# A change to a kernel

A Trainium2 kernel in raw Bass. Each change is traced through the code before it is run; then its result is given, and at the end why.

## The inputs

From the reference program:

~~~python
kernel_name = 'mk_flamingo_gated_d2_seqx_r4_ec4d10'
~~~

The reference program's inputs, by name, type and shape:

~~~text
x: float32 [4, 1024, 256]
ctx_1024: float32 [4, 77, 256]
mask_BxSxS2_bk0: bool [4, 1024, 77]
mask_1x1xSxS2_bk0: bool [1, 1, 1024, 77]
g_xattn: float32 [2]
g_ffn: float32 [2]
L0_xattn_Wq: float32 [256, 256]
L0_xattn_Wk: float32 [256, 256]
L0_xattn_Wv: float32 [256, 256]
L0_ffn_A: float32 [6, 100, 16]
L0_ffn_B: float32 [6, 16, 256]
L0_ffn_w_gate: float32 [256, 6]
L0_ffn_wt_w: float32 [256, 256]
L0_ffn_wt_b: float32 [256]
L0_ffn_wd_w: float32 [256, 256]
L0_ffn_wd_b: float32 [256]
L0_ffn_scale: float32 [1]
L1_xattn_Wv: float32 [16, 16]
L1_xattn_Wk: float32 [16, 16]
L1_xattn_Wq: float32 [16, 16]
L1_xattn_Wo: float32 [256, 256]
L1_xattn_bo: float32 [256]
L1_ffn_g_info: float32 [12, 2, 256]
L1_ffn_W_qkv: float32 [256, 768]
L1_ffn_W_proj: float32 [256, 256]
L1_ffn_b_proj: float32 [256]
~~~

## The kernel

This version passes the check below. Parts that the changes do not touch are left out, as marked.

~~~python
from contextlib import ExitStack
import numpy as np
import concourse.bass as bass
from concourse import mybir
F32 = mybir.dt.float32
BF16 = mybir.dt.bfloat16
U8 = mybir.dt.uint8
ALU = mybir.AluOpType
ACT = mybir.ActivationFunctionType
AX = mybir.AxisListType.X
B, S, C = 4, 1024, 256
KX = 77
H, D = 16, 16
E, L, R = 6, 100, 16
REG = 5
P = 128
T = B * S
NT = T // P
NC = T // 512
TB = S // P
UNITS = B * 4
BIG = 2.0 ** 66
LN_EPS = 1e-5
TINY = float(np.finfo(np.float32).eps)
Q_ORDER, K_ORDER = (0, 0, 0, 1, 1, 2), (0, 1, 2, 0, 1, 0)
SR = 96
NEG_ROW, POS_ROW, MAX_ROW = 96, 97, 98
def build_program(nc, ins, out):
    ctx = ExitStack()
    with ctx:
        def sb(name, shape, dt=F32):
            return ctx.enter_context(nc.sbuf_tensor(name, shape, dt))
        def sem(name):
            return ctx.enter_context(nc.semaphore(name))
        X = sb("X", [P, NT, C])
# ... lines 36 to 39 left out
        XNT = R1[:, :].rearrange("p (j t) -> p j t", j=2)
        XN = sb("XN", [P, 2, 4, C])
# ... lines 42 to 44 left out
        mhalf = sb("mhalf", [P, NT])
        identF = sb("identF", [P, P])
        identB = sb("identB", [P, P], BF16)
        gates = sb("gates", [P, 4])
        small = sb("small", [P, 640])
        ps = ctx.enter_context(nc.psum_tensor("ps", [P, 4096], F32))
        def bank(i, n=1):
            return ps[:, 512 * i:512 * (i + n)]
        W = sb("W", [P, 4608])
        at = [0]
        def w(n):
            at[0] += n
            assert at[0] <= 4608
            return W[:, at[0] - n:at[0]]
        def w2(n):
            return w(2 * n).rearrange("p (j n) -> p j n", j=2)
# ... lines 61 to 67 left out
        def wa(a, n, j=None):
            v = wA[:, a:a + n]
            return v if j is None else v.rearrange("p (j n) -> p j n", j=j)
# ... lines 71 to 73 left out
        BW = sb("BW", [P, C])
# ... lines 75 to 84 left out
        s_x = [sem(f"x_loaded{b}") for b in range(B)]
# ... lines 86 to 95 left out
        s_xn = sem("chunk_normalised")
        s_tr = sem("chunk_transposed")
# ... lines 98 to 120 left out
        s_x1 = sem("x1_added")
# ... lines 122 to 124 left out
        OHT = R4[0:98, 0:2048].bitcast(BF16)
# ... lines 126 to 128 left out
        comb = R3f.rearrange("p (i c) -> p i c", i=NT)
        zfix = R4[:, 2048:4096].rearrange("p (u n) -> p u n", u=2)
# ... lines 131 to 142 left out
        s_xg = sem("gated_ln_added")
# ... lines 144 to 160 left out
        s_dl = sem("delta_product")
        s_de = sem("delta_exp")
        s_z1 = sem("zero_found")
        s_z2 = sem("zero_replaced")
        s_ln = sem("combined_log")
        s_x2 = sem("x2_added")
        XP = nc.dram_tensor("x_parts", (3, C, T), BF16).ap()
        KXP = nc.dram_tensor("ctx_key_parts", (3, C, B * KX), BF16).ap()
        K1s = R2f[0:SR, 0:2464].bitcast(BF16).rearrange("p (h n) -> p h n", h=H)
        V1a = R2f[0:KX, 2464:4512].rearrange("p (b h d) -> p b h d", b=B, h=H)
# ... lines 171 to 173 left out
        HS = R2f[0:4, 5434:5588].bitcast(BF16).rearrange("p (j n) -> p j n", j=4)
# ... lines 175 to 180 left out
        PB = R3f[:, 4096:7168].bitcast(BF16).rearrange("p (u a j n) -> p u a j n", u=2, a=3, j=2)
# ... lines 182 to 198 left out
        s_v1m = sem("ctx_values_preset")
# ... lines 200 to 220 left out
        s_xb = sem("bias_added")
        s_onT = sem("heads_transposed")
        s_onc = sem("heads_copied")
        s_wo = sem("projected")
        s_x3 = sem("x3_added")
        STACK_DMAS = 6
        QP = nc.dram_tensor("q_parts", (3, B * C, S), BF16).ap()
        KP = nc.dram_tensor("k_parts", (3, B * C, S), BF16).ap()
        MR = nc.dram_tensor("max_rows", (2, 16, P), BF16).ap()
        CR = nc.dram_tensor("class_rows", (4, B, 4, S), BF16).ap()
        KT = R2[:, :].rearrange("p (j t) -> p j t", j=2)
# ... lines 232 to 237 left out
        QST = [v.bitcast(BF16).rearrange("p (j n) -> p j n", j=4)
               for v in (R4[:, 0:2048], R2[:, 0:2048], R2[:, 4096:6144])]
        KST = [v.bitcast(BF16).rearrange("p (j n) -> p j n", j=4)
               for v in (R4[:, 2048:4096], R2[:, 2048:4096], R2[:, 6144:8192])]
        VST = [R5[:, 1024 * n:1024 * n + 1024].rearrange("p (k j d) -> p k j d", k=TB, j=4) for n in range(3)]
        regn = R5[0:REG, 3072:4096].rearrange("p (b c) -> p b c", b=B)
        PR = W[:, 0:4096].rearrange("p (u j n) -> p u j n", u=2, j=4)
# ... lines 245 to 252 left out
        rn2 = W[:, 2816:3328]
# ... lines 254 to 264 left out
        QR = sm2[:, 240:280].rearrange("p (j b r) -> p j b r", j=2, b=B)
# ... lines 266 to 281 left out
        MX = sm2[:, 728:760].rearrange("p (u q j) -> p u q j", u=2, q=4)
# ... lines 283 to 289 left out
        s_c2 = sem("class_constants")
# ... lines 291 to 304 left out
        s_kl = sem("k_part_l")
        s_qw = sem("q_parts_written")
        s_kw2 = sem("k_parts_written")
        s_qrr = sem("register_queries_kept")
        s_sim = sem("sim_products")
        s_sc2 = sem("sim_chain")
        s_rp = sem("norms_inverted")
        s_mmt = sem("extremes_transposed")
        s_mmb = sem("extremes_broadcast")
        s_clt = sem("classes_transposed")
# ... lines 315 to 342 left out
        SIM_READ, CLS_DONE = 2, 23
        STACK2_DMAS = 14
        PLAN = [[("tile", n)] for n in range(30)] + [[], []] + [[("tile", 30), ("tile", 31), ("out", 1)]]
# ... lines 346 to 348 left out
        PLAN_LAST = [[] for _ in range(32)] + [[("out", 1)]]
# ... lines 350 to 352 left out
        TURNS = sum(len(x) for x in PLAN)
        flat, flat_last = sum(PLAN, []), sum(PLAN_LAST, [])
        ROWS1, ROWS0, ROWS1_LAST = flat.index(("rows", 1)), flat.index(("rows", 0)), flat_last.index(("rows", 1))
        def ln_chunk_buf(c):
            return XN[:, c % 2]
        @block.sync
        def _(sp):
            for b in range(B):
                sp.dma_start(X[:, TB * b:TB * b + TB, :],
                             ins["x"][b].rearrange("(i p) c -> p i c", p=P)).then_inc(s_x[b], 16)
            for dst, src in ((ctxT, ins["ctxT"]), (wk0, ins["wk0T"]), (wq0, ins["wq0"]), (wv0, ins["wv0T"])):
                sp.dma_start(dst, src.rearrange("(j p) n -> p j n", p=P)).then_inc(s_w0, 16)
            for b in range(B):
                sp.dma_start(M0[:, b, :], ins["mask0T"][b]).then_inc(s_m0, 16)
            for i, n in enumerate(("g_xattn", "g_ffn")):
                sp.dma_start(graw[:, 2 * i:2 * i + 2],
                             ins[n].rearrange("(a n) -> a n", a=1).to_broadcast([P, 2])).then_inc(s_g, 16)
            sp.dma_start(wg, ins["w_gate"].rearrange("(j p) n -> p j n", p=P)).then_inc(s_wf, 16)
            sp.dma_start(ballT, ins["ballT"].rearrange("(j p) n -> p j n", p=P)).then_inc(s_wf, 16)
# ... lines 372 to 396 left out
            def write_parts(n, dst):
                sp.wait_ge(s_pl, n + 1)
                sp.dma_start(dst, PB[:, n % 2]).then_inc(s_pw[n % 2], 16)
            def load_x_stack(u):
                b, hg = u // 4, u % 4
                if u >= 3:
                    sp.wait_ge(s_sc, 8 * (u - 2))
                for n, p in enumerate(Q_ORDER):
                    sp.dma_start(Xs[u % 3][16 * n:16 * n + 16],
                                 XP[p, 64 * hg:64 * hg + 64, S * b:S * b + S]
                                 .rearrange("(j d) t -> d j t", d=D)).then_inc(s_xs[u % 3], 16)
# ... lines 408 to 440 left out
            def load_stacks(u, j):
                for dst, parts, order in ((QST[j], QP, Q_ORDER), (KST[j], KP, K_ORDER)):
                    for n, a in enumerate(order):
                        src = parts[a].rearrange("(u j d) t -> u d j t", u=UNITS, d=D)
                        sp.dma_start(dst[16 * n:16 * n + 16], src[u]).then_inc(s_stk[j], 16)
                for dst, k in ((QST[j], 0), (KST[j], 2)):
                    sp.dma_start(dst[NEG_ROW:POS_ROW + 1],
                                 CRu[k:k + 2].rearrange("k u t -> u k t")[u].unsqueeze(1)
                                 .to_broadcast([2, 4, S])).then_inc(s_stk[j], 16)
            def store_row(j, half, filled, stored):
                sp.wait_ge(s_tfree, filled)
                sp.dma_start(MR[half], mro[:, half, :]).then_inc(s_mrw[half], 16)
                sp.wait_ge(s_mrw[half], 16 * stored + 16)
                sp.dma_start(QST[j][MAX_ROW:MAX_ROW + 1, :, 512 * half:512 * half + 512],
                             MR[half].rearrange("(h q) n -> h (q n)", h=4).unsqueeze(0)).then_inc(s_row[half], 16)
# ... lines 456 to 463 left out
            def body_sp(u, j, last=False, load=True):
                base = 2 + TURNS0 + TURNS * u + 1
                store_row(j, 1, base + (ROWS1_LAST if last else ROWS1), u)
                if not last:
                    store_row((j + 1) % 3, 0, base + ROWS0, u + 1)
                if load:
                    sp.wait_ge(s_pv2, 2 + 16 * (u + 1))
                    load_stacks(u + 3, j)
# ... lines 472 to 478 left out
            for c in range(NC):
                sp.wait_ge(s_x3, NC + c + 1)
                sp.dma_start(out[c // 2].rearrange("(i p) c -> p i c", p=P)[:, 4 * (c % 2):4 * (c % 2) + 4, :],
                             X[:, 4 * c:4 * c + 4, :]).then_inc(s_out, 16)
            sp.wait_ge(s_out, 16 * NC)
        @block.gpsimd
        def _(pool):
            pool.memset(identF[:, :], 0.0).then_inc(s_const, 1)
            pool.memset(blk[:, :], 1.0).then_inc(s_const, 1)
            pool.memset(mhalf[:, :], -0.5).then_inc(s_const, 1)
            pool.memset(masked, 1e-9 * 16.0).then_inc(s_const, 1)
            pool.wait_ge(s_const, 4)
# ... lines 491 to 497 left out
            pool.affine_select(out=blk[:, :], in_=blk[:, :], compare_op=ALU.is_ge, fill=0.0,
                               base=15, pattern=[[16, 8]], channel_multiplier=-1).then_inc(s_const, 1)
            def ln_rstd(k):
                for b in range(B):
                    v = slice(TB * b, TB * b + TB)
                    pool.wait_ge(s_ag, B * k + b + 1)
                    pool.tensor_scalar(rstd[:, v], mv[:, v, 1], LN_EPS, None, ALU.add).then_inc(s_rs, 1)
                    pool.wait_ge(s_rs, 2 * (B * k + b) + 1)
                    pool.tensor_tensor(rstd[:, v], rstd[:, v], mhalf[:, v], ALU.pow).then_inc(s_rs, 1)
            ln_rstd(0)
            pool.memset(A1x[0:L, :], 1.0).then_inc(s_fc, 1)
            pool.wait_ge(s_fc, 1)
            pool.memset(A1x[0:1, 0:97], 0.0).then_inc(s_fc, 1)
            for e in range(E):
                pool.memset(wtie[:, e:e + 1], float(E - e)).then_inc(s_fc, 1)
            ln_rstd(1)
            for c in range(NC):
                v = comb[:, 4 * c:4 * c + 4, :]
                pool.wait_ge(s_de, c + 1)
                if c >= 2:
                    pool.wait_ge(s_z2, c - 1)
                pool.tensor_scalar(zfix[:, c % 2].rearrange("p (i n) -> p i n", i=4), v, 0.0, TINY,
                                   ALU.is_equal, ALU.mult).then_inc(s_z1, 1)
                pool.wait_ge(s_z1, c + 1)
                pool.tensor_tensor(v, v, zfix[:, c % 2].rearrange("p (i n) -> p i n", i=4), ALU.add).then_inc(s_z2, 1)
            ln_rstd(2)
            pool.wait_ge(s_dl, NC)
            pool.memset(V1a, 0.0).then_inc(s_v1m, 1)
            pool.wait_ge(s_v1m, 1)
            pool.memset(V1a[:, :, :, D:D + 1], 1.0).then_inc(s_v1m, 1)
            pool.wait_ge(s_w1, 16 * 28)
            pool.wait_ge(s_gt, 1)
            pool.tensor_scalar(bo1[:, :], bo1[:, :], gates[:, 1:2], None, ALU.mult).then_inc(s_gb, 1)
            pool.wait_ge(s_gb, 1)
            def last_parts(k, n0):
                for c in range(NC):
                    n = n0 + c
                    pool.wait_ge(s_pm, n + 1)
                    pool.tensor_tensor(PB[:, n % 2, 2], xres[:, n % 2], PB[:, n % 2, 1],
                                       ALU.subtract).then_inc(s_pl, 1)
            last_parts(2, 0)
            for b in range(B):
                pool.wait_ge(s_xn, NC * 2 + 2 * b + 2)
                xs = X[:, TB * b:TB * b + TB, :]
                pool.tensor_tensor(xs, xs, bo1[:, :].unsqueeze(1).to_broadcast([P, TB, C]), ALU.add).then_inc(s_xb, 1)
            pool.memset(Rfull, 0.0).then_inc(s_c2, 1)
            pool.memset(regm, 0.0).then_inc(s_c2, 1)
            pool.memset(ones2, 1.0).then_inc(s_c2, 1)
            pool.memset(onesb, 1.0).then_inc(s_c2, 1)
            pool.wait_ge(s_c2, 4)
            for q in range(2):
                v = Rfull[64 * q:64 * q + 64]
                pool.affine_select(out=v, in_=v, compare_op=ALU.not_equal, fill=1.0, base=0,
                                   pattern=[[-REG, 8], [-1, REG]], channel_multiplier=1).then_inc(s_c2, 1)
                pool.wait_ge(s_c2, 5 + q)
            for b in range(B):
                pool.memset(regm[0:REG, TB * b:TB * b + 1], 1.0).then_inc(s_c2, 1)
            pool.wait_ge(s_c2, 6 + B)
            pool.wait_ge(s_qk, 1)
            pool.wait_ge(s_qc, 3)
            pool.tensor_tensor(qgn, qgn, mhalf[:, 0:2], ALU.pow).then_inc(s_qc, 1)
            pool.tensor_scalar(bp2[:, :], bp2[:, :], gates[:, 3:4], None, ALU.mult).then_inc(s_gb2, 1)
            ln_rstd(3)
            for c in range(NC):
                pool.wait_ge(s_qm, c + 1)
                pool.tensor_tensor(PB2[:, 0, 2], res2[:, 0], PB2[:, 0, 1], ALU.subtract).then_inc(s_ql, 1)
                pool.wait_ge(s_km, c + 1)
                pool.tensor_tensor(PB2[:, 1, 2], res2[:, 1], PB2[:, 1, 1], ALU.subtract).then_inc(s_kl, 1)
            pool.wait_ge(s_sc2, 1)
            pool.tensor_tensor(rn2, rn2, mhalf[:, 0:1].to_broadcast([P, 512]), ALU.pow).then_inc(s_rp, 1)
            pool.wait_ge(s_sim, NC)
            pool.wait_ge(s_rp, 1)
            pool.memset(KST[0][NEG_ROW:MAX_ROW + 1], 1.0).then_inc(s_one, 1)
            pool.wait_ge(s_rq, B)
            for j in (1, 2):
# ... lines 573 to 583 left out
            def stage_values(u, j):
                pool.tensor_copy(VST[j][:, :, :, 0:D].unsqueeze(1),
                                 V2[:, bass.ds(u, 1)].rearrange("p u k (j d) -> p u k j d", j=4)).then_inc(s_vst, 1)
# ... lines 587 to 590 left out
            for b in range(B):
                xs = X[:, TB * b:TB * b + TB, :]
                pool.tensor_tensor(xs, xs, bp2[:, :].unsqueeze(1).to_broadcast([P, TB, C]), ALU.add).then_inc(s_xb2, 1)
            with pool.Fori(0, 4) as i:
                for j in range(3):
# ... lines 596 to 600 left out
        def _(act):
            act.wait_ge(s_g, 32)
            act.activation(gates[:, :], graw, ACT.Tanh).then_inc(s_gt, 1)
            for n, (dst, i, rows, cols) in enumerate(
                    [(kT0[:, j, :], 4 + j, P, 308) for j in range(2)]
# ... lines 606 to 611 left out
            def ln_copy(k):
                for c in range(NC):
                    act.wait_ge(s_tr, NC * k + c + 1)
                    act.copy(XNT[:, :, 512 * c:512 * c + 512],
                             bank(2 * (c % 2), 2).rearrange("p (j t) -> p j t", j=2)).then_inc(s_xt, 1)
# ... lines 617 to 635 left out
                act.wait_ge(s_at, c + 1)
                act.copy(aT[:, 512 * c:512 * c + 512], bank(6 + c % 2)[0:L, :]).then_inc(s_atc, 1)
            act.wait_ge(s_atc, NC)
            for c in range(NC):
                act.wait_ge(s_dl, c + 1)
                act.activation(comb[:, 4 * c:4 * c + 4, :],
                               bank(2 * (c % 2), 2).rearrange("p (i n) -> p i n", i=4), ACT.Exp,
                               scale=fscale).then_inc(s_de, 1)
            for c in range(NC):
                v = comb[:, 4 * c:4 * c + 4, :]
                act.wait_ge(s_z2, c + 1)
                act.activation(v, v, ACT.Ln).then_inc(s_ln, 1)
            act.wait_ge(s_k1, 1)
            act.copy(k1T, bank(4, 2).rearrange("p (j n) -> p j n", j=2)[:, :, 0:308]).then_inc(s_k1c, 1)
            act.wait_ge(s_k1, 2)
            act.copy(kpart[:, 0], bank(6, 2).rearrange("p (j n) -> p j n", j=2)[:, :, 0:308]).then_inc(s_k1c, 1)
            act.wait_ge(s_kr, 1)
            act.wait_ge(s_v1, 1)
            act.wait_ge(s_v1m, 2)
            for j in range(2):
                act.copy(V1a[:, :, 8 * j:8 * j + 8, 0:D],
# ... lines 657 to 664 left out
            def max_rows1(u):
                for q in range(2):
                    act.wait_ge(s_mt, 2 * u + q + 1)
                    if u >= 1:
                        act.wait_ge(s_sc, 8 * u - 4 + 4 * q)
                    act.copy(mrow[:, 512 * q:512 * q + 512], bank(2)[0:4, :]).then_inc(s_mrc, 1)
            def copy_out1(m):
                act.wait_ge(s_pv, m + 1)
                if m >= 2:
                    act.wait_ge(s_ot1, m - 1)
                act.copy(Oe[:, m % 2], bank(7)).then_inc(s_oc, 1)
# ... lines 676 to 689 left out
            def heads_copy(k):
                for c in range(NC):
                    n = NC * k + c
                    act.wait_ge(s_onT, n + 1)
                    if n >= 2:
                        act.wait_ge(s_wo, n - 1)
                    act.copy(OnT[:, c % 2], bank(2 * (c % 2), 2).rearrange("p (j t) -> p j t", j=2)).then_inc(s_onc, 1)
            heads_copy(0)
# ... lines 698 to 702 left out
            for c in range(NC):
                q = bank(2, 2).rearrange("p (j t) -> p j t", j=2)
                act.wait_ge(s_qp, 3 * c + 1)
                if c >= 2:
                    act.wait_ge(s_sim, c - 1)
                    act.wait_ge(s_qrr, c // 2)
                act.copy(Qf[:, c % 2], q).then_inc(s_qf, 1)
# ... lines 710 to 719 left out
                act.copy(PB2[:, 1, 0], KT[:, :, 512 * c:512 * c + 512]).then_inc(s_kh, 1)
                act.wait_ge(s_krs, c + 1)
                act.copy(PB2[:, 1, 1], res2[:, 1]).then_inc(s_km, 1)
            for b in range(B):
                act.wait_ge(s_rm, 2 * b + 2)
                if b >= 1:
                    act.wait_ge(s_rpt, b)
# ... lines 727 to 733 left out
            def body_act(u, j):
                for s in range(16):
                    act.wait_ge(s_pv2, 16 * u + s + 1)
                    for h in range(4):
                        n = 4 * s + h
                        act.wait_ge(s_sco, 64 * u + n + 1)
                        act.activation(PR[:, s % 2, h, :], bank(4 + (64 * j + n) % 3), ACT.Exp,
                                       scale=0.25).then_inc(s_sfree, 1)
                    if s in (8, 15):
                        act.wait_ge(s_pv2, 16 * u + s // 8 * 8 + 8 + 2 if s == 15 else 16 * u + 10)
                        act.copy(Oe2[:, s // 15, :], bank(7)).then_inc(s_oe2, 1)
            act.sem_inc(s_sfree, 3)
# ... lines 746 to 750 left out
            for c in range(NC):
                n = NC + c
                act.wait_ge(s_onT, n + 1)
                if c >= 2:
                    act.wait_ge(s_wo, n - 1)
                act.copy(OnT2[:, c % 2], bank(2 * (c % 2), 2).rearrange("p (j t) -> p j t", j=2)).then_inc(s_onc, 1)
        @block.tensor
        def _(pe):
# ... lines 759 to 777 left out
            def ln_transposes(k):
                pe.wait_ge(s_const, 8)
                for c in range(NC):
                    pe.wait_ge(s_xn, NC * k + c + 1)
                    if NC * k + c >= 2:
                        pe.wait_ge(s_xt, NC * k + c - 1)
                    for j in range(2):
                        for i in range(4):
                            mm = pe.transpose(bank(2 * (c % 2) + j)[:, P * i:P * i + P],
                                              ln_chunk_buf(c)[:, i, P * j:P * j + P], identF[:, :])
                    mm.then_inc(s_tr, 1)
            ln_transposes(0)
            def scores0(b):
                if b < 2:
                    pe.wait_ge(s_ksc, 6)
                else:
                    pe.wait_ge(s_e0, b - 1)
                for q in range(2):
                    for i in range(2):
                        mm = pe.matmul(bank(4 + 2 * (b % 2) + q)[0:KX, :], KW0[:, i, KX * b:KX * b + KX],
                                       XNT[:, i, S * b + 512 * q:S * b + 512 * q + 512],
                                       start=(i == 0), stop=(i == 1))
                mm.then_inc(s_s0, 1)
# ... lines 801 to 930 left out
            def max_transposes1(u):
                pe.wait_ge(s_mn, u + 1)
                for q in range(2):
                    if 2 * u + q >= 1:
                        pe.wait_ge(s_mrc, 2 * u + q)
                    for i in range(4):
                        mm = pe.transpose(bank(2)[0:4, P * i:P * i + P], Mn[:, u % 2, 4 * q + i, :], identF[:, :])
                    mm.then_inc(s_mt, 1)
# ... lines 939 to 951 left out
            def values1(m):
                u = m // 2
                pe.wait_ge(s_e1, 4 * m + 4)
                if m >= 1:
                    pe.wait_ge(s_oc, m)
                for j in range(4):
                    mm = pe.matmul(bank(7)[32 * j:32 * j + 32, :], V1a[:, u // 4, 4 * (u % 4) + j, :],
                                   P1[:, m % 2, j, :], start=True, stop=True)
                mm.then_inc(s_pv, 1)
            def out_transposes1(m):
                pe.wait_ge(s_oc, m + 1)
                if m >= 1:
                    pe.wait_ge(s_on, m)
                for i in range(4):
                    mm = pe.transpose(bank(3)[:, P * i:P * i + P], Oe[:, m % 2, P * i:P * i + P], identF[:, :])
                mm.then_inc(s_ot1, 1)
# ... lines 968 to 983 left out
                def transposes(c):
                    n = NC * k + c
                    ready(c)
                    if n >= 2:
                        pe.wait_ge(s_onc, n - 1)
                    for j in range(2):
                        for i in range(4):
                            mm = pe.transpose(bank(2 * (c % 2) + j)[:, P * i:P * i + P],
                                              On[:, 4 * c + i, P * j:P * j + P], identF[:, :])
                    mm.then_inc(s_onT, 1)
# ... lines 994 to 1025 left out
            def sim_products(c):
                pe.wait_ge(s_qs, c + 1)
                for i in range(4):
                    for j in range(2):
                        o = 16 * (4 * c + i) + 8 * j
                        first = c == 0 and i == 0 and j == 0
                        pe.matmul(bank(0)[:, o:o + 8], Qsq[:, c % 2, j, P * i:P * i + P], blk[:, :],
                                  start=first, stop=True, skip_group_check=True)
                        mm = pe.matmul(bank(1)[:, o:o + 8], Qf[:, c % 2, j, P * i:P * i + P], qgb[:, j, :],
                                       start=first, stop=True, skip_group_check=True)
                mm.then_inc(s_sim, 1)
# ... lines 1037 to 1068 left out
            def register_scores(b):
                if b >= 2:
                    pe.wait_ge(s_rex, b - 1)
                for q in range(2):
                    t = slice(S * b + 512 * q, S * b + 512 * q + 512)
                    for j in range(2):
                        o = bank(2 + 2 * (b % 2) + q)[64 * j:64 * j + 64, :]
                        pe.matmul(o, Qbd[:, b, j, :], KT[:, j, t], start=True, stop=False)
                        mm = pe.matmul(o, onesb, crow[:, t], start=False, stop=True)
                mm.then_inc(s_rq, 1)
# ... lines 1079 to 1106 left out
            def take_turn(n, k):
                pe.wait_ge(s_tfree, n + 1)
                return bank(2 * (k % 2), 2)
            def max_tile(n, k, a, j):
                pl = take_turn(n, k)
                q, h = a // 4, a % 4
                for i in range(2):
                    mm = pe.matmul(pl[:, 512 * i:512 * i + 512], QST[j][0:MAX_ROW, h, P * q:P * q + P],
                                   KST[j][0:MAX_ROW, h, 512 * i:512 * i + 512], start=True, stop=True)
                mm.then_inc(s_turn, 1)
            def max_rows(n, k, half, seen):
                pl = take_turn(n, k)
                pe.wait_ge(s_neg, seen)
                pe.transpose(pl[0:16, 0:P], MXn[:, half].rearrange("p j q -> p (j q)"), identF[:, :]).then_inc(s_turn, 1)
            def out_turn(n, k, half, seen):
                pl = take_turn(n, k)
                pe.wait_ge(s_oe2, seen)
                for i in range(4):
                    mm = pe.transpose(pl[:, P * i:P * i + P], Oe2[:, half, P * i:P * i + P], identF[:, :])
                mm.then_inc(s_turn, 1)
            def values2(u, s, j):
                half, k = s // 8, s % 8
                pe.wait_ge(s_sfree, 3 + 64 * u + 4 * s + 4)
                if k == 0:
                    pe.wait_ge(s_oe2, 2 * u + half + 1)
                for h in range(4):
                    mm = pe.matmul(bank(7)[32 * h:32 * h + 32, :], VST[j][:, k, h, :], PR[:, s % 2, h, :],
                                   start=(k == 0), stop=(k == TB - 1))
                mm.then_inc(s_pv2, 1)
# ... lines 1136 to 1183 left out
            def transposes2(c):
                n = NC + c
                if c >= 2:
                    pe.wait_ge(s_onc, n - 1)
                for j in range(2):
                    for i in range(4):
                        b, t = c // 2, 4 * (c % 2) + i
                        mm = pe.transpose(bank(2 * (c % 2) + j)[:, P * i:P * i + P],
                                          On2[:, t, C * b + P * j:C * b + P * j + P], identF[:, :])
                mm.then_inc(s_onT, 1)
            transposes2(0)
            for c in range(NC):
# ... lines 1196 to 1199 left out
                if c >= 2:
                    pe.wait_ge(s_x3, n - 1)
                for i in range(4):
                    o = bank(4 + 2 * (c % 2) + i // 2)[:, C * (i % 2):C * (i % 2) + C]
                    for j in range(2):
                        mm = pe.matmul(o, OnT2[:, c % 2, j, P * i:P * i + P], wproj[:, j, :],
                                       start=(i % 2 == 0 and j == 0), stop=(j == 1), skip_group_check=True)
                mm.then_inc(s_wo, 1)
        @block.vector
        def _(dve):
            def ln(k, ready, then):
                for b in range(B):
                    ready(b)
                    for i in range(TB * b, TB * b + TB):
                        dve.bn_stats(stats[:, i, :], X[:, i, :]).then_inc(s_st, 1)
                    for i in range(TB * b, TB * b + TB):
                        dve.wait_ge(s_st, NT * k + i + 1)
                        ins_ = dve.bn_aggr(mv[:, i, :], stats[:, i, :])
                    ins_.then_inc(s_ag, 1)
                for c in range(NC):
                    dve.wait_ge(s_rs, 2 * (B * k + c // 2) + 2)
                    if NC * k + c >= 2:
                        dve.wait_ge(s_tr, NC * k + c - 1)
                    for i in range(4):
                        ins_ = dve.tensor_scalar(ln_chunk_buf(c)[:, i, :], X[:, 4 * c + i, :],
                                                 mv[:, 4 * c + i, 0:1], rstd[:, 4 * c + i:4 * c + i + 1],
                                                 ALU.subtract, ALU.mult)
                    ins_.then_inc(s_xn, 1)
                    then(c)
            ln(0, lambda b: dve.wait_ge(s_x[b], 16), lambda c: None)
            dve.wait_ge(s_const, 8)
            dve.wait_ge(s_m0, 64)
            dve.wait_ge(s_gt, 1)
            for b in range(B):
                sc = bank(4 + 2 * (b % 2), 2)[0:KX, :]
                dve.wait_ge(s_s0, b + 1)
                dve.copy_predicated(sc, M0[:, b, :], masked.to_broadcast([KX, S])).then_inc(s_mk0, 1)
                dve.wait_ge(s_mk0, b + 1)
                dve.tensor_reduce(mx0[:, b:b + 1], sc, AX, ALU.max).then_inc(s_mx0, 1)
                dve.wait_ge(s_mx0, b + 1)
                dve.tensor_scalar(nb0[:, b:b + 1], mx0[:, b:b + 1], -1.0 / 16, None, ALU.mult).then_inc(s_nb0, 1)
                dve.wait_ge(s_e0, b + 1)
                dve.reciprocal(rd0[:, b:b + 1], den0[:, b:b + 1]).then_inc(s_rd0, 1)
                dve.wait_ge(s_rd0, b + 1)
                dve.tensor_scalar(V0s[:, b, :], V0[:, b, :], rd0[:, b:b + 1], gates[0:KX, 0:1],
                                  ALU.mult, ALU.mult).then_inc(s_v0, 1)
                for g in range(4):
                    dve.wait_ge(s_o0, 4 * b + g + 1)
                    xs = X[:, TB * b + 2 * g:TB * b + 2 * g + 2, :]
                    dve.tensor_tensor(xs, bank(g).rearrange("p (i c) -> p i c", i=2), xs, ALU.add).then_inc(s_x1, 1)
            def gated_ln(c):
                if c >= 2:
                    dve.wait_ge(s_xg, c - 1)
                dve.wait_ge(s_xn, NC + c + 1)
                xs = X[:, 4 * c:4 * c + 4, :]
                dve.scalar_tensor_tensor(xs, ln_chunk_buf(c), gates[:, 2:3], xs, ALU.mult, ALU.add).then_inc(s_xg, 1)
            ln(1, lambda b: dve.wait_ge(s_x1, 4 * b + 4), gated_ln)
            G = bank(7)[:, 0:E * NT].rearrange("p (i e) -> p i e", e=E)
            dve.wait_ge(s_fc, 2 + E)
            dve.wait_ge(s_gl, 1)
            dve.tensor_reduce(gmx, G, AX, ALU.max).then_inc(s_gc, 1)
            dve.wait_ge(s_gc, 1)
            dve.tensor_tensor(eq6, G, gmx.unsqueeze(2).to_broadcast([P, NT, E]), ALU.is_equal).then_inc(s_gc, 1)
            dve.wait_ge(s_gc, 2)
            dve.tensor_tensor(eq6, eq6, wtie.unsqueeze(1).to_broadcast([P, NT, E]), ALU.mult).then_inc(s_gc, 1)
            dve.wait_ge(s_gc, 3)
            dve.tensor_reduce(gm2, eq6, AX, ALU.max).then_inc(s_gc, 1)
            dve.wait_ge(s_gc, 4)
            dve.tensor_tensor(eq6, eq6, gm2.unsqueeze(2).to_broadcast([P, NT, E]), ALU.is_equal).then_inc(s_gc, 1)
            dve.wait_ge(s_gc, 5)
            dve.tensor_copy(OH96[:, :, 0:NB16].rearrange("p i (e r) -> p i e r", e=E),
                            eq6.unsqueeze(3).to_broadcast([P, NT, E, R])).then_inc(s_gc, 1)
            dve.memset(OH96[:, :, NB16:98], 1.0).then_inc(s_gc, 1)
            for c in range(NC):
# ... lines 1274 to 1277 left out
            def attn_norm(c):
                v = slice(4 * c, 4 * c + 4)
                dve.wait_ge(s_ae, c + 1)
                dve.tensor_reduce(asum[:, v, :], attn[:, v, :], AX, ALU.add).then_inc(s_as, 1)
                dve.wait_ge(s_as, c + 1)
                dve.reciprocal(arec[:, v, :], asum[:, v, :]).then_inc(s_ar, 1)
                dve.wait_ge(s_ar, c + 1)
                dve.tensor_tensor(attn[:, v, :], attn[:, v, :], arec[:, v, :].to_broadcast([P, 4, L]),
                                  ALU.mult).then_inc(s_an, 1)
# ... lines 1287 to 1298 left out
                v = slice(512 * c, 512 * c + 512)
                dve.wait_ge(s_u, c + 1)
                dve.tensor_tensor(usel[:, v], bank(4 + c % 2)[0:98, :], OHT[:, v], ALU.mult).then_inc(s_us, 1)
            for c in range(NC):
                xs = X[:, 4 * c:4 * c + 4, :]
                dve.wait_ge(s_ln, c + 1)
                dve.scalar_tensor_tensor(xs, comb[:, 4 * c:4 * c + 4, :], gates[:, 2:3], xs,
                                         ALU.mult, ALU.add).then_inc(s_x2, 1)
            dve.wait_ge(s_w1, 16 * 28)
            for i in range(3):
                dve.tensor_tensor(bd[:, i, :].rearrange("p (g d) -> p g d", g=8),
                                  w16[:, i, :].unsqueeze(1).to_broadcast([P, 8, 16]),
                                  blk[:, :].unsqueeze(2).to_broadcast([P, 8, 16]), ALU.mult).then_inc(s_bd, 1)
            dve.wait_ge(s_m1, 16)
            dve.tensor_scalar(mb1, M1u, -1.0, BIG, ALU.add, ALU.mult).then_inc(s_mk1, 1)
            dve.tensor_copy(I4.rearrange("p (j n) -> p j n", j=4),
                            identB[0:KX, 0:KX].unsqueeze(1).to_broadcast([KX, 4, KX])).then_inc(s_mk1, 1)
            dve.tensor_copy(HS, identB[0:4, 0:4].unsqueeze(2).to_broadcast([4, 4, KX])).then_inc(s_mk1, 1)
            dve.wait_ge(s_k1c, 2)
            dve.tensor_tensor(kr1, bank(6, 2).rearrange("p (j n) -> p j n", j=2)[:, :, 0:308], kpart[:, 0],
# ... lines 1319 to 1324 left out
            dve.tensor_copy(kpart[:, 2], kr1).then_inc(s_kr, 2)
            def residue(c):
                dve.wait_ge(s_ph, c + 1)
                if c >= 2:
                    dve.wait_ge(s_pl, c - 1)
                dve.tensor_tensor(xres[:, c % 2], bank(2 * (c % 2), 2).rearrange("p (j t) -> p j t", j=2),
                                  PB[:, c % 2, 0], ALU.subtract).then_inc(s_pr, 1)
            ln(2, lambda b: dve.wait_ge(s_x2, 2 * b + 2), lambda c: residue(c - 1) if c >= 1 else None)
            residue(NC - 1)
            def reduce1(u, qs):
                for q in qs:
                    n = 8 * u + q
                    dve.wait_ge(s_mp, n + 1)
                    dve.tensor_reduce(M1[:, u % 2, q, :],
                                      bank(n % 2)[:, 0:4 * KX].rearrange("p (j n) -> p j n", j=4), AX,
                                      ALU.max).then_inc(s_mr, 1)
            def negate1(u):
                if u >= 2:
                    dve.wait_ge(s_mt, 2 * u - 2)
                dve.wait_ge(s_mr, 8 * u + 8)
                dve.tensor_scalar(Mn[:, u % 2], M1[:, u % 2], -1.0, None, ALU.mult).then_inc(s_mn, 1)
            def normalise1(m):
                u, q = m // 2, m % 2
                b, hg = u // 4, u % 4
                O = bank(3).rearrange("p (q j d) -> p q j d", q=4, j=4)
                dve.wait_ge(s_ot1, m + 1)
                if m >= 1:
                    dve.wait_ge(s_on, m)
                dve.reciprocal(rc1, O[:, :, :, D]).then_inc(s_rc, 1)
                dve.wait_ge(s_rc, m + 1)
                dst = On[:, TB * b + 4 * q:TB * b + 4 * q + 4, 64 * hg:64 * hg + 64]
                dve.tensor_tensor(dst.rearrange("p q (j d) -> p q j d", j=4), O[:, :, :, 0:D],
                                  rc1.unsqueeze(3).to_broadcast([P, 4, 4, D]), ALU.mult).then_inc(s_on, 1)
            reduce1(0, range(8))
            negate1(0)
# ... lines 1360 to 1368 left out
                    normalise1(2 * u - 1)
            normalise1(2 * UNITS - 2)
            normalise1(2 * UNITS - 1)
            def add_projected(k, gate, ready):
                for c in range(NC):
                    dve.wait_ge(s_wo, NC * k + c + 1)
                    ready(c)
                    xs = X[:, 4 * c:4 * c + 4, :]
                    dve.scalar_tensor_tensor(xs, bank(4 + 2 * (c % 2), 2).rearrange("p (i n) -> p i n", i=4),
                                             gate, xs, ALU.mult, ALU.add).then_inc(s_x3, 1)
            add_projected(0, gates[:, 1:2], lambda c: dve.wait_ge(s_xb, c // 2 + 1))
            dve.wait_ge(s_qgl, 16)
            dve.tensor_tensor(qg2, qgc, qgc, ALU.mult).then_inc(s_qc, 1)
            dve.tensor_copy(BBm.rearrange("p (g d) -> p g d", g=8),
                            blk[:, :].unsqueeze(2).to_broadcast([P, 8, 16])).then_inc(s_qc, 1)
            dve.wait_ge(s_qk, 1)
            dve.tensor_copy(qgn, bank(6)[:, 0:2]).then_inc(s_qc, 1)
            dve.wait_ge(s_qc, 4)
            dve.tensor_tensor(qgn, qgn, qgc, ALU.mult).then_inc(s_qc, 1)
            dve.wait_ge(s_qc, 5)
            for j in range(2):
                dve.tensor_scalar(qgb[:, j, :], blk[:, :], qgn[:, j:j + 1], None, ALU.mult).then_inc(s_qc, 1)
            ln(3, lambda b: dve.wait_ge(s_x3, 2 * b + 2), lambda c: None)
            for c in range(NC):
                if c == 0:
                    dve.wait_ge(s_tr, 4 * NC)
# ... lines 1395 to 1402 left out
                if c >= 1:
                    dve.wait_ge(s_kl, c)
                dve.tensor_tensor(res2[:, 1], kt, PB2[:, 1, 0], ALU.subtract).then_inc(s_krs, 1)
                dve.wait_ge(s_qp, 3 * c + 3)
# ... lines 1407 to 1414 left out
            ch = [0]
            def link(ins_, wait=True):
                ch[0] += 1
                ins_.then_inc(s_sc2, 1)
                if wait:
                    dve.wait_ge(s_sc2, ch[0])
            dve.wait_ge(s_sim, NC)
            dve.wait_ge(s_c2, 6 + B)
            link(dve.tensor_copy(rn2, bank(0)))
            dve.wait_ge(s_rp, 1)
            link(dve.tensor_tensor(dt2, bank(1), rn2, ALU.mult))
            assert ch[0] == SIM_READ
            link(dve.tensor_reduce(simr, dt2.rearrange("p (i h) -> p i h", h=H), AX, ALU.add))
            link(dve.tensor_scalar(simc, simr, 1.0 / H, None, ALU.mult))
# ... lines 1429 to 1453 left out
            for j in range(2):
                dve.tensor_tensor(Qbd[:, :, j, 0:8 * REG].rearrange("p b (g r) -> p b g r", g=8),
                                  QR[:, j].unsqueeze(2).to_broadcast([P, B, 8, REG]),
                                  blk[:, :].unsqueeze(1).unsqueeze(3).to_broadcast([P, B, 8, REG]),
                                  ALU.mult).then_inc(s_qrr, 1)
            dve.tensor_reduce(rmask, Rfull, AX, ALU.add).then_inc(s_c2, 1)
            dve.tensor_reduce(Rsel, Rfull.rearrange("p g r -> p r g"), AX, ALU.add).then_inc(s_c2, 1)
            dve.wait_ge(s_c2, 8 + B)
            def register_values(b):
                dve.wait_ge(s_rex, b + 1)
                dve.reciprocal(rrd[:, b:b + 1], rden[:, b:b + 1]).then_inc(s_rc2, 1)
                dve.wait_ge(s_rc2, b + 1)
                dve.wait_ge(s_rv, b + 1)
# ... lines 1467 to 1474 left out
                dve.wait_ge(s_rsm, b + 1)
                dve.tensor_scalar(regn[:, b, :], bank(1)[0:REG, 0:C], 0.5, None, ALU.mult).then_inc(s_rgn, 1)
            for b in range(B):
                dve.wait_ge(s_rq, b + 1)
                dve.tensor_reduce(rmx[:, b:b + 1], bank(2 + 2 * (b % 2), 2), AX, ALU.max).then_inc(s_rm, 1)
                dve.wait_ge(s_rm, 2 * b + 1)
                dve.tensor_scalar(rnm[:, b:b + 1], rmx[:, b:b + 1], -0.25, None, ALU.mult).then_inc(s_rm, 1)
                if b >= 1:
                    register_values(b - 1)
            register_values(B - 1)
            def turn_wait(n):
                dve.wait_ge(s_turn, n + 1)
            def reduce_tile(n, k, a):
                half, q, h = a // 16, a // 4 % 4, a % 4
                turn_wait(n)
                dve.tensor_reduce(MX[:, half, h, q:q + 1], bank(2 * (k % 2), 2), AX, ALU.max).then_inc(s_tfree, 1)
            def negate(n, half):
                dve.wait_ge(s_tfree, 2 + n)
                dve.tensor_scalar(MXn[:, half], MX[:, half], -1.0, None, ALU.mult).then_inc(s_neg, 1)
            def rows_turn(n, k, half):
                turn_wait(n)
                dve.tensor_copy(mro[:, half, :], bank(2 * (k % 2))[0:16, 0:P]).then_inc(s_tfree, 1)
            def normalise2(n, k, u, half):
                O = bank(2 * (k % 2)).rearrange("p (q j d) -> p q j d", q=4, j=4)
                dve.wait_ge(s_tfree, 2 + n)
                turn_wait(n)
                dve.reciprocal(rc2, O[:, :, :, D]).then_inc(s_rc2, 1)
                dve.wait_ge(s_rc2, 2 * u + half + 1 + B)
                dst = On2[:, 4 * half:4 * half + 4, bass.ds(64 * u, 64)].rearrange("p q (j d) -> p q j d", j=4)
                dve.tensor_tensor(dst, O[:, :, :, 0:D], rc2.unsqueeze(3).to_broadcast([P, 4, 4, D]),
                                  ALU.mult).then_inc(s_tfree, 1)
# ... lines 1506 to 1543 left out
def kernel(**inputs):
# ... lines 1545 to 1580 left out
    for name, a in lay.items():
        a = _np.ascontiguousarray(a)
        arrays[f"in_{name}"] = a
        args[name] = nc.dram_tensor(f"in_{name}", a.shape, _mybir.dt.from_np(a.dtype), kind="ExternalInput").ap()
    out = nc.dram_tensor("out_0", (B, S, C), F32, kind="ExternalOutput").ap()
# ... lines 1586 to 1589 left out
~~~

## The check

Each version is built for the chip and then run in the instruction-level simulator with its race detector on. The run must end, and the outputs must be finite and agree with the reference within bounds. A version can fail by a data race, a semaphore race, a deadlock, NaN or inf, wrong values, a read of memory that it has not written, or a refusal by the build. The simulator fills memory that was never written with NaN and refuses most reads of bytes that still belong to an earlier tile.

## Change 1, to the kernel above

~~~diff
--- before.py
+++ after.py
@@ -308,7 +308,7 @@
         s_qrr = sem("register_queries_kept")
         s_sim = sem("sim_products")
         s_sc2 = sem("sim_chain")
-        s_rp = sem("norms_inverted")
+        s_rp = sem("norms_made")
         s_mmt = sem("extremes_transposed")
         s_mmb = sem("extremes_broadcast")
         s_clt = sem("classes_transposed")
@@ -511,20 +511,7 @@
             for e in range(E):
                 pool.memset(wtie[:, e:e + 1], float(E - e)).then_inc(s_fc, 1)
             ln_rstd(1)
-            for c in range(NC):
-                v = comb[:, 4 * c:4 * c + 4, :]
-                pool.wait_ge(s_de, c + 1)
-                if c >= 2:
-                    pool.wait_ge(s_z2, c - 1)
-                pool.tensor_scalar(zfix[:, c % 2].rearrange("p (i n) -> p i n", i=4), v, 0.0, TINY,
-                                   ALU.is_equal, ALU.mult).then_inc(s_z1, 1)
-                pool.wait_ge(s_z1, c + 1)
-                pool.tensor_tensor(v, v, zfix[:, c % 2].rearrange("p (i n) -> p i n", i=4), ALU.add).then_inc(s_z2, 1)
             ln_rstd(2)
-            pool.wait_ge(s_dl, NC)
-            pool.memset(V1a, 0.0).then_inc(s_v1m, 1)
-            pool.wait_ge(s_v1m, 1)
-            pool.memset(V1a[:, :, :, D:D + 1], 1.0).then_inc(s_v1m, 1)
             pool.wait_ge(s_w1, 16 * 28)
             pool.wait_ge(s_gt, 1)
             pool.tensor_scalar(bo1[:, :], bo1[:, :], gates[:, 1:2], None, ALU.mult).then_inc(s_gb, 1)
@@ -552,21 +539,18 @@
                 pool.wait_ge(s_c2, 5 + q)
             for b in range(B):
                 pool.memset(regm[0:REG, TB * b:TB * b + 1], 1.0).then_inc(s_c2, 1)
-            pool.wait_ge(s_c2, 6 + B)
+            ln_rstd(3)
             pool.wait_ge(s_qk, 1)
             pool.wait_ge(s_qc, 3)
             pool.tensor_tensor(qgn, qgn, mhalf[:, 0:2], ALU.pow).then_inc(s_qc, 1)
             pool.tensor_scalar(bp2[:, :], bp2[:, :], gates[:, 3:4], None, ALU.mult).then_inc(s_gb2, 1)
-            ln_rstd(3)
             for c in range(NC):
                 pool.wait_ge(s_qm, c + 1)
                 pool.tensor_tensor(PB2[:, 0, 2], res2[:, 0], PB2[:, 0, 1], ALU.subtract).then_inc(s_ql, 1)
                 pool.wait_ge(s_km, c + 1)
                 pool.tensor_tensor(PB2[:, 1, 2], res2[:, 1], PB2[:, 1, 1], ALU.subtract).then_inc(s_kl, 1)
-            pool.wait_ge(s_sc2, 1)
-            pool.tensor_tensor(rn2, rn2, mhalf[:, 0:1].to_broadcast([P, 512]), ALU.pow).then_inc(s_rp, 1)
+            pool.wait_ge(s_kl, NC)
             pool.wait_ge(s_sim, NC)
-            pool.wait_ge(s_rp, 1)
             pool.memset(KST[0][NEG_ROW:MAX_ROW + 1], 1.0).then_inc(s_one, 1)
             pool.wait_ge(s_rq, B)
             for j in (1, 2):
@@ -636,15 +620,18 @@
                 act.wait_ge(s_at, c + 1)
                 act.copy(aT[:, 512 * c:512 * c + 512], bank(6 + c % 2)[0:L, :]).then_inc(s_atc, 1)
             act.wait_ge(s_atc, NC)
+            def log(c):
+                v = comb[:, 4 * c:4 * c + 4, :]
+                act.wait_ge(s_z2, c + 1)
+                act.activation(v, v, ACT.Ln).then_inc(s_ln, 1)
             for c in range(NC):
                 act.wait_ge(s_dl, c + 1)
                 act.activation(comb[:, 4 * c:4 * c + 4, :],
                                bank(2 * (c % 2), 2).rearrange("p (i n) -> p i n", i=4), ACT.Exp,
                                scale=fscale).then_inc(s_de, 1)
-            for c in range(NC):
-                v = comb[:, 4 * c:4 * c + 4, :]
-                act.wait_ge(s_z2, c + 1)
-                act.activation(v, v, ACT.Ln).then_inc(s_ln, 1)
+                if c >= 1:
+                    log(c - 1)
+            log(NC - 1)
             act.wait_ge(s_k1, 1)
             act.copy(k1T, bank(4, 2).rearrange("p (j n) -> p j n", j=2)[:, :, 0:308]).then_inc(s_k1c, 1)
             act.wait_ge(s_k1, 2)
@@ -720,6 +707,8 @@
                 act.copy(PB2[:, 1, 0], KT[:, :, 512 * c:512 * c + 512]).then_inc(s_kh, 1)
                 act.wait_ge(s_krs, c + 1)
                 act.copy(PB2[:, 1, 1], res2[:, 1]).then_inc(s_km, 1)
+            act.wait_ge(s_sim, NC)
+            act.activation(rn2, bank(0), ACT.Sqrt).then_inc(s_rp, 1)
             for b in range(B):
                 act.wait_ge(s_rm, 2 * b + 2)
                 if b >= 1:
@@ -1207,30 +1196,36 @@
                 mm.then_inc(s_wo, 1)
         @block.vector
         def _(dve):
-            def ln(k, ready, then):
+            def ln_stats(k, before):
                 for b in range(B):
-                    ready(b)
+                    before(b)
                     for i in range(TB * b, TB * b + TB):
                         dve.bn_stats(stats[:, i, :], X[:, i, :]).then_inc(s_st, 1)
                     for i in range(TB * b, TB * b + TB):
                         dve.wait_ge(s_st, NT * k + i + 1)
                         ins_ = dve.bn_aggr(mv[:, i, :], stats[:, i, :])
                     ins_.then_inc(s_ag, 1)
-                for c in range(NC):
+                    if b == 2:
+                        ln_chunks(k, range(2), lambda c: None)
+            def ln_chunks(k, chunks, then):
+                for c in chunks:
                     dve.wait_ge(s_rs, 2 * (B * k + c // 2) + 2)
                     if NC * k + c >= 2:
                         dve.wait_ge(s_tr, NC * k + c - 1)
+                    if k == 1 and c >= 2:
+                        dve.wait_ge(s_xg, c - 1)
                     for i in range(4):
                         ins_ = dve.tensor_scalar(ln_chunk_buf(c)[:, i, :], X[:, 4 * c + i, :],
                                                  mv[:, 4 * c + i, 0:1], rstd[:, 4 * c + i:4 * c + i + 1],
                                                  ALU.subtract, ALU.mult)
                     ins_.then_inc(s_xn, 1)
                     then(c)
-            ln(0, lambda b: dve.wait_ge(s_x[b], 16), lambda c: None)
+            ln_stats(0, lambda b: dve.wait_ge(s_x[b], 16))
+            ln_chunks(0, range(2, NC), lambda c: None)
             dve.wait_ge(s_const, 8)
             dve.wait_ge(s_m0, 64)
             dve.wait_ge(s_gt, 1)
-            for b in range(B):
+            def xattn0_batch(b):
                 sc = bank(4 + 2 * (b % 2), 2)[0:KX, :]
                 dve.wait_ge(s_s0, b + 1)
                 dve.copy_predicated(sc, M0[:, b, :], masked.to_broadcast([KX, S])).then_inc(s_mk0, 1)
@@ -1247,13 +1242,15 @@
                     dve.wait_ge(s_o0, 4 * b + g + 1)
                     xs = X[:, TB * b + 2 * g:TB * b + 2 * g + 2, :]
                     dve.tensor_tensor(xs, bank(g).rearrange("p (i c) -> p i c", i=2), xs, ALU.add).then_inc(s_x1, 1)
+                dve.wait_ge(s_x1, 4 * b + 4)
             def gated_ln(c):
-                if c >= 2:
-                    dve.wait_ge(s_xg, c - 1)
                 dve.wait_ge(s_xn, NC + c + 1)
                 xs = X[:, 4 * c:4 * c + 4, :]
                 dve.scalar_tensor_tensor(xs, ln_chunk_buf(c), gates[:, 2:3], xs, ALU.mult, ALU.add).then_inc(s_xg, 1)
-            ln(1, lambda b: dve.wait_ge(s_x1, 4 * b + 4), gated_ln)
+            ln_stats(1, xattn0_batch)
+            for c in range(2):
+                gated_ln(c)
+            ln_chunks(1, range(2, NC), gated_ln)
             G = bank(7)[:, 0:E * NT].rearrange("p (i e) -> p i e", e=E)
             dve.wait_ge(s_fc, 2 + E)
             dve.wait_ge(s_gl, 1)
@@ -1299,16 +1296,38 @@
                 v = slice(512 * c, 512 * c + 512)
                 dve.wait_ge(s_u, c + 1)
                 dve.tensor_tensor(usel[:, v], bank(4 + c % 2)[0:98, :], OHT[:, v], ALU.mult).then_inc(s_us, 1)
-            for c in range(NC):
-                xs = X[:, 4 * c:4 * c + 4, :]
-                dve.wait_ge(s_ln, c + 1)
-                dve.scalar_tensor_tensor(xs, comb[:, 4 * c:4 * c + 4, :], gates[:, 2:3], xs,
-                                         ALU.mult, ALU.add).then_inc(s_x2, 1)
             dve.wait_ge(s_w1, 16 * 28)
             for i in range(3):
                 dve.tensor_tensor(bd[:, i, :].rearrange("p (g d) -> p g d", g=8),
                                   w16[:, i, :].unsqueeze(1).to_broadcast([P, 8, 16]),
                                   blk[:, :].unsqueeze(2).to_broadcast([P, 8, 16]), ALU.mult).then_inc(s_bd, 1)
+            def replace_zeros(c):
+                v = comb[:, 4 * c:4 * c + 4, :]
+                z = zfix[:, c % 2].rearrange("p (i n) -> p i n", i=4)
+                dve.wait_ge(s_de, c + 1)
+                if c >= 2:
+                    dve.wait_ge(s_z2, c - 1)
+                dve.tensor_scalar(z, v, 0.0, TINY, ALU.is_equal, ALU.mult).then_inc(s_z1, 1)
+                dve.wait_ge(s_z1, c + 1)
+                dve.tensor_tensor(v, v, z, ALU.add).then_inc(s_z2, 1)
+            def add_log(c):
+                xs = X[:, 4 * c:4 * c + 4, :]
+                dve.wait_ge(s_ln, c + 1)
+                dve.scalar_tensor_tensor(xs, comb[:, 4 * c:4 * c + 4, :], gates[:, 2:3], xs,
+                                         ALU.mult, ALU.add).then_inc(s_x2, 1)
+            def x2_batch(b):
+                for c in (2 * b, 2 * b + 1):
+                    if c == 0:
+                        replace_zeros(0)
+                    if c + 1 < NC:
+                        replace_zeros(c + 1)
+                    add_log(c)
+                dve.wait_ge(s_x2, 2 * b + 2)
+            ln_stats(2, x2_batch)
+            dve.wait_ge(s_dl, NC)
+            dve.memset(V1a, 0.0).then_inc(s_v1m, 1)
+            dve.wait_ge(s_v1m, 1)
+            dve.memset(V1a[:, :, :, D:D + 1], 1.0).then_inc(s_v1m, 1)
             dve.wait_ge(s_m1, 16)
             dve.tensor_scalar(mb1, M1u, -1.0, BIG, ALU.add, ALU.mult).then_inc(s_mk1, 1)
             dve.tensor_copy(I4.rearrange("p (j n) -> p j n", j=4),
@@ -1329,7 +1348,8 @@
                     dve.wait_ge(s_pl, c - 1)
                 dve.tensor_tensor(xres[:, c % 2], bank(2 * (c % 2), 2).rearrange("p (j t) -> p j t", j=2),
                                   PB[:, c % 2, 0], ALU.subtract).then_inc(s_pr, 1)
-            ln(2, lambda b: dve.wait_ge(s_x2, 2 * b + 2), lambda c: residue(c - 1) if c >= 1 else None)
+            ln_chunks(2, range(2, NC), lambda c: residue(c - 2))
+            residue(NC - 2)
             residue(NC - 1)
             def reduce1(u, qs):
                 for q in qs:
@@ -1369,14 +1389,15 @@
                     normalise1(2 * u - 1)
             normalise1(2 * UNITS - 2)
             normalise1(2 * UNITS - 1)
-            def add_projected(k, gate, ready):
-                for c in range(NC):
-                    dve.wait_ge(s_wo, NC * k + c + 1)
-                    ready(c)
+            def x3_batch(b):
+                for c in (2 * b, 2 * b + 1):
+                    dve.wait_ge(s_wo, c + 1)
+                    dve.wait_ge(s_xb, b + 1)
                     xs = X[:, 4 * c:4 * c + 4, :]
                     dve.scalar_tensor_tensor(xs, bank(4 + 2 * (c % 2), 2).rearrange("p (i n) -> p i n", i=4),
-                                             gate, xs, ALU.mult, ALU.add).then_inc(s_x3, 1)
-            add_projected(0, gates[:, 1:2], lambda c: dve.wait_ge(s_xb, c // 2 + 1))
+                                             gates[:, 1:2], xs, ALU.mult, ALU.add).then_inc(s_x3, 1)
+                dve.wait_ge(s_x3, 2 * b + 2)
+            ln_stats(3, x3_batch)
             dve.wait_ge(s_qgl, 16)
             dve.tensor_tensor(qg2, qgc, qgc, ALU.mult).then_inc(s_qc, 1)
             dve.tensor_copy(BBm.rearrange("p (g d) -> p g d", g=8),
@@ -1388,7 +1409,7 @@
             dve.wait_ge(s_qc, 5)
             for j in range(2):
                 dve.tensor_scalar(qgb[:, j, :], blk[:, :], qgn[:, j:j + 1], None, ALU.mult).then_inc(s_qc, 1)
-            ln(3, lambda b: dve.wait_ge(s_x3, 2 * b + 2), lambda c: None)
+            ln_chunks(3, range(2, NC), lambda c: None)
             for c in range(NC):
                 if c == 0:
                     dve.wait_ge(s_tr, 4 * NC)
@@ -1420,8 +1441,8 @@
                     dve.wait_ge(s_sc2, ch[0])
             dve.wait_ge(s_sim, NC)
             dve.wait_ge(s_c2, 6 + B)
-            link(dve.tensor_copy(rn2, bank(0)))
             dve.wait_ge(s_rp, 1)
+            link(dve.reciprocal(rn2, rn2))
             link(dve.tensor_tensor(dt2, bank(1), rn2, ALU.mult))
             assert ch[0] == SIM_READ
             link(dve.tensor_reduce(simr, dt2.rearrange("p (i h) -> p i h", h=H), AX, ALU.add))
~~~

### Trace

1. The diff, hunk by hunk.
 - `s_rp` is renamed, a string only.
 - Pool loses the zero replacement (`comb`, `zfix`, `s_z1`, `s_z2`) and the `V1a` memsets (`s_dl`, `s_v1m`).
 - Pool loses the wait `s_c2 >= 6 + B`. `ln_rstd(3)` moves before the `s_qk` wait. The `rn2` power goes, and `s_kl >= NC` replaces the `s_rp` wait.
 - ACT interleaves Exp and Ln over `comb`, and gains a Sqrt from `bank(0)` to `rn2`.
 - DVE splits `ln` into `ln_stats` and `ln_chunks`. Chunks 0 and 1 are emitted at `b == 2`, inside the statistics.
 - The x1, x2 and x3 additions become the `before(b)` hooks.
 - `bd` moves ahead of x2. Zero replacement and `V1a` memsets go to DVE.
 - `residue` now lags the chunk by two.
 - `link(tensor_copy(rn2, bank(0)))` becomes `link(reciprocal(rn2, rn2))`.

2. Zero replacement: can DVE and ACT block each other?
 - ACT runs Exp0, Exp1, Ln0, Exp2, Ln1, up to Exp7, Ln6, Ln7.
 - DVE runs zeros 0, zeros 1, `add_log(0)`, zeros 2, `add_log(1)`, up to zeros 7, `add_log(6)`, `add_log(7)`.
 - Zeros 1 needs `s_de >= 2`, and Exp1 precedes Ln0. Ln0 needs `s_z2 >= 1`, already issued. `add_log(0)` needs `s_ln >= 1`. Zeros 2 needs `s_de >= 3`, from Exp2 after Ln0.
 - The middle trip c=4 needs zeros 5 (`s_de >= 6`) and then `s_ln >= 5`; Ln4 follows Exp5. The last is Ln7, after `s_z2 >= 8`. There is no cycle.
 - `zfix[0]` is rewritten by zeros 2 only after `s_z2 >= 1`.

3. Pool order and `ln_rstd`.
 - In `ln_stats(3)`, DVE waits at `b == 2` for `s_rs >= 2*12+2 = 26`.
 - Pool reaches `ln_rstd(3)` before `s_qk` and `s_qc >= 3`; DVE now serves `s_qc` after the statistics. The move is what avoids a deadlock.
 - `ln_rstd(2)` directly follows `ln_rstd(1)`, so the k=2 wait `s_rs >= 18` is served too.
 - `s_c2` still gets 4+2+4 = 10 Pool increments. DVE waits for 10 before adding its two, so that count stands.

4. The norms.
 - ACT waits `s_sim >= 8`, writes `rn2`, and increments `s_rp`. DVE waits `s_rp >= 1` before the in-place reciprocal.
 - The reciprocal and the product make `ch[0] == 2`, matching `SIM_READ`.
 - ScalarE may read PSUM and write SBUF. The Trainium skill (ScalarE: Activation LUTs) measured at most 58 ULP for sqrt over [1,2). A flipped class boundary is a small risk only.
 - DVE reads only `bank(1)`, after `s_rp`, so no bank is shared at that moment.

5. Pool's `KST[0]` memset.
 - The removed `s_rp` wait also covered completion of Pool's earlier work. `s_kl >= NC` now covers the subtractions, and `s_sim >= NC` remains.
 - Printed lines show no other user of those bytes losing its order.

6. `V1a` and `bd`.
 - DVE waits `s_dl >= NC`, presets zeros, waits `s_v1m >= 1`, then writes ones. ACT waits `s_v1m >= 2` before its copies.
 - `bd` is now written before the delta products are known to be finished. Its bytes and the `s_w1` loads are in left-out lines, so this stays undecided.

7. `PB` over `comb`.
 - `PB` is `R3f[:, 4096:7168]`. Comb chunk 6 is columns 6144:7168, read late by `add_log(6)`.
 - The first two high parts cover 4096:4608 and 5632:6144, which are chunks 4 and 5. Both were consumed before `s_xn` for k=2 rises.
 - ACT's printed sequence also waits `s_v1m >= 2`, which follows all of x2. This overlap is ordered.

8. `s_xg` in `ln_chunks(1)`.
 - `gated_ln(0)` and `gated_ln(1)` run before chunk 2, which waits `s_xg >= 1`. Chunk 3 waits 2, and `gated_ln(2)` has made 3. Chunk 7 waits 6. All are reachable.
 - Each `XN` half is read by its gated addition before it is rewritten.

9. What did the old `s_xn` promise to TensorE at k=1?
 - Before the change, all four cross-attention batches ran first, and `ready(b)` waited `s_x1` up to 16 before chunk 0. So `s_xn >= 9` implied that every read of `bank(g)`, g=0..3, was complete.
 - Now DVE runs batches 0, 1 and 2 with statistics, then chunks 0 and 1, which raise `s_xn` to 9 and 10. Only then does `xattn0_batch(3)` run.
 - That batch waits `s_o0 >= 13` to 16 and reads `bank(0)` to `bank(3)` into `X`.

10. TensorE's side of k=1.
 - `ln_transposes(1)`, c=0, waits `s_const >= 8`, `s_xn >= 9` and `s_xt >= 7`. It writes banks 0 and 1.
 - None of these waits mentions batch 3. `s_xt >= 7` was met by the k=0 copies.
 - TensorE's own order puts the transposes after its batch-3 value products, but says nothing of DVE's reads.
 - c=1 waits `s_xn >= 10` and `s_xt >= 8`, then writes banks 2 and 3. Those are read by batch 3 for g=2 and g=3.
 - After the g=3 product, the printed waits let the transposes start while DVE is still on `dve.tensor_tensor(xs, bank(g)..., xs, ALU.add)`.
 - The Trainium skill (PSUM — Partial Sum Buffer) says a TensorE write and a VectorE read of one bank and quadrant together raise a collision. It asks for semaphores guarding the bank.
 - A wait on `s_x1 >= 16` before `ln_transposes(1)` could sit in lines 801 to 930. No printed line shows one, and the old order made it unnecessary.

11. The same question at k=2.
 - `s_xn >= 18` now implies only `s_de >= 7`, from zeros 6. Transposes c=1 write banks 2 and 3, last read by Exp7.
 - Key products between them may wait for `s_k1c`, which ACT raises after all Exps. That path is not printed.
 - The old order was chunk c, `residue(c-1)`, chunk c+1. Chunk c+1's `s_xn` therefore followed the residue that read the bank about to be overwritten.
 - Now chunk 2's `s_xn` precedes `residue(0)`, while transposes c=2 rewrite banks 0 and 1. Only a wait in a left-out TensorE line could protect them. This is a second lost guarantee.

12. The same question at k=3.
 - x3 reads banks 4 to 7, and the transposes write banks 0 to 3. Those were freed by `s_onc` before the last projections.
 - The matmul into `bank(6)` needs `s_qc`, raised after x3. Nothing is lost here.

13. Weighing.
 - Counts and slots close, and no cycle was found.
 - The early `s_xn` at k=1 removes the only printed order between batch 3's DVE reads of banks 0 to 3 and TensorE's transposes into them. It is met first, ahead of the k=2 cases.
 - The remaining doubt is an unseen TensorE wait on `s_x1`. The forecast is a data race on PSUM banks 0 to 3.

Verdict before the run: it fails with a data race (chance of passing: 37 in 100).

### Result

The version passed the check.

## Why change 1 passed

A near version failed with a data race:

~~~text
RaceCondition: Single-core race (core 0)
WRITE(XN) without proper synchronization with prior op READ(XN) which is DVE instruction #205, but this WRITE is only synchronized with DVE instructions through #196.
Prior Instruction I-8651 : DVE TensorScalarPtr wait:S[chunk_normalised]>=9 out=[dt.float32@X_set:[[8192, 128], [1, 1024]]] in=[dt.float32@XN_set:[[2048, 128], [1, 1024]], dt.float32@gates_set+2:[[4, 128], [1, 1]], dt.float32@X_set:[[8192, 128], [1, 1024]]] op0=AluOpType.mult reverse0=False op1=AluOpType.add reverse1=False apply_transpose=False is_tensor_scalar_addr=False is_scalar_tensor_tensor=True is_tensor_tensor_scan=False negate_second_output=False  update:S[gated_ln_added]++1
[cut]
~~~

From that version to this one:

~~~diff
--- before.py
+++ after.py
@@ -540,10 +540,9 @@
             for b in range(B):
                 pool.memset(regm[0:REG, TB * b:TB * b + 1], 1.0).then_inc(s_c2, 1)
-            pool.wait_ge(s_c2, 6 + B)
+            ln_rstd(3)
             pool.wait_ge(s_qk, 1)
             pool.wait_ge(s_qc, 3)
             pool.tensor_tensor(qgn, qgn, mhalf[:, 0:2], ALU.pow).then_inc(s_qc, 1)
             pool.tensor_scalar(bp2[:, :], bp2[:, :], gates[:, 3:4], None, ALU.mult).then_inc(s_gb2, 1)
-            ln_rstd(3)
             for c in range(NC):
                 pool.wait_ge(s_qm, c + 1)
@@ -551,4 +550,5 @@
                 pool.wait_ge(s_km, c + 1)
                 pool.tensor_tensor(PB2[:, 1, 2], res2[:, 1], PB2[:, 1, 1], ALU.subtract).then_inc(s_kl, 1)
+            pool.wait_ge(s_kl, NC)
             pool.wait_ge(s_sim, NC)
             pool.memset(KST[0][NEG_ROW:MAX_ROW + 1], 1.0).then_inc(s_one, 1)
@@ -1213,4 +1213,6 @@
                     if NC * k + c >= 2:
                         dve.wait_ge(s_tr, NC * k + c - 1)
+                    if k == 1 and c >= 2:
+                        dve.wait_ge(s_xg, c - 1)
                     for i in range(4):
                         ins_ = dve.tensor_scalar(ln_chunk_buf(c)[:, i, :], X[:, 4 * c + i, :],
@@ -1243,6 +1245,4 @@
                 dve.wait_ge(s_x1, 4 * b + 4)
             def gated_ln(c):
-                if c >= 2:
-                    dve.wait_ge(s_xg, c - 1)
                 dve.wait_ge(s_xn, NC + c + 1)
                 xs = X[:, 4 * c:4 * c + 4, :]
~~~

The easiest place to break is the reuse of `XN` at k=1. `ln_chunk_buf(c)` is `XN[:, c % 2]`, so chunk 2 overwrites what `gated_ln(0)` reads. In the passing kernel, `gated_ln(1)` waited `s_xn >= 10`. Chunk 1 raised that after `gated_ln(0)` on the same queue, so the wait also covered that read.

The change issues chunks 0 and 1 early, at `b == 2`. `gated_ln(0)` and `gated_ln(1)` come later, so `s_xn` 9 and 10 say nothing of their reads.

The near version kept the `s_xg` wait inside `gated_ln`, after the write of its own chunk. Its message names the `XN` read that waits `chunk_normalised >= 9`, which is `gated_ln(0)`, DVE #205, while the write was synchronized only through #196. The cut message does not show the writer, but the next printed write of that half is chunk 2's `tensor_scalar`. #196 fits the last `bn_stats` of batch 3: the eight `bn_aggr` that follow it are #197 to #204, and `gated_ln(0)` is #205.

Here `if k == 1 and c >= 2: dve.wait_ge(s_xg, c - 1)` stands before the write. Chunk 2 waits for 1, chunk 3 for 2, chunk 7 for 6, each the gated addition that last read that half.

The rule that one DVE instruction needs proper synchronization against an earlier one that reads the bytes it writes comes from the message. What the chip does with this pair was not run.

The trace in hindsight. Step 10 went wrong, and step 13 ranked it first: "the printed waits let the transposes start". It treated the absence of a printed wait on `s_x1` as a missing order, and step 9's "promise" of `s_xn` as the only one. The printed facts show just that `s_xn` no longer covers batch 3's reads. They do not show the race, and the diff leaves the TensorE block untouched. Batches 0 to 3 all reuse `bank(g)`, so TensorE already needed some order against the additions of batches 0 to 2, apart from `s_xn`. That order need not reach batch 3, but it shows that left-out TensorE lines must hold waits of this kind, which should have lowered the claim. Step 10 also states TensorE's order, transposes after the batch-3 value products, although neither the products nor the call `ln_transposes(1)` is printed. The passing run reports no such race in this version, nor the one suggested in step 11.

Step 12 states that the product into `bank(6)` waits on `s_qc`; no printed line shows that wait.

Step 8 reached the true risk and counted its waits correctly. It did not note that the `s_xg` wait had moved from after the write to before it, which is what the early chunks require.

To carry over. When chunks of a double buffer are issued earlier than their same-engine readers, check that each rewrite follows a wait that covers the reader, such as one on the reader's own semaphore, or an explicit drain; a wait on the producer's count may have covered the reader only through the old order.
